# A change to a kernel

A Trainium2 kernel in raw Bass. Each change is traced through the code before it is run; then its result is given, and at the end why.

## The inputs

The reference program's inputs, by name, type and shape:

~~~text
L0_attn_x: float32 [16, 256, 128]
L0_attn_Wq: float32 [128, 128]
L0_attn_bq: float32 [128]
L0_attn_Wk: float32 [2, 128, 128]
L0_attn_bk: float32 [2, 128]
L0_attn_Wv: float32 [2, 128, 128]
L0_attn_bv: float32 [2, 128]
L0_attn_Wo: float32 [128, 128]
L0_attn_bo: float32 [128]
L0_attn_ln_g: float32 [128]
L0_attn_ln_b: float32 [128]
L0_ffn_wqkv: float32 [2, 128, 1536]
L0_ffn_q_scale: float32 [2, 64]
L0_ffn_k_scale: float32 [2, 64]
L0_ffn_wo: float32 [2, 512, 128]
L0_ffn_ln_g: float32 [2, 128]
L0_ffn_ln_b: float32 [2, 128]
L0_ffn_w1: float32 [2, 128, 682]
L0_ffn_b1: float32 [2, 682]
L0_ffn_w2: float32 [2, 341, 128]
L0_ffn_b2: float32 [2, 128]
L1_attn_w_q: float32 [16, 64, 128]
L1_attn_w_k: float32 [16, 64, 128]
L1_attn_w_v: float32 [16, 64, 128]
L1_attn_w_o: float32 [1024, 128]
L1_ffn_Wr: float32 [128, 8]
L1_ffn_W1: float32 [8, 128, 512]
L1_ffn_W2: float32 [8, 512, 128]
~~~

## The kernel

This version passes the check below. Parts that the changes do not touch are left out, as marked.

~~~python
from contextlib import ExitStack
import concourse.bass as bass
from concourse import mybir
F32 = mybir.dt.float32
F32R = mybir.dt.float32r
BF16 = mybir.dt.bfloat16
I32 = mybir.dt.int32
ACT = mybir.ActivationFunctionType
ALU = mybir.AluOpType
AX = mybir.AxisListType.X
P = 128
BANK = 512
C = 6
SEQ, TOK, DIM = 16, 256, 128
TILES = TOK // P
EPS = 1e-5
SILU_SET, LN_EXP_SET, GELU_SET = "silu_and_others", "natural_log_exp_and_others", "gelu_and_others"
LA_H, LA_D = 16, 8
LO_H, LO_D, LAYERS = 8, 64, 2
# ... lines 20 to 22 left out
CA_H, CA_D = 16, 64
EXPERTS, FFN, CAP = 8, 512, 1280
BLK = 512
NBLK = SEQ * TOK // BLK
# ... lines 27 to 29 left out
        self.eng, self.sem, self.per, self.k = eng, sem, per_round, 0
    def at(self, rounds):
        self.before, self.k = rounds * self.per, 0
# ... lines 33 to 65 left out
def linear_attention(nc, M, dram):
    ctx = ExitStack()
    with ctx:
        sb = lambda name, shape, dt=F32: ctx.enter_context(nc.sbuf_tensor(name, shape, dt))
        sem = lambda name: ctx.enter_context(nc.semaphore(name))
        HALF = LA_H * 2 * LA_D
# ... lines 72 to 82 left out
        on = [sb(f"on{u}", [P, TILES, DIM]) for u in range(2)]
        o_fea = [sb(f"o_fea{u}", [P, TOK]) for u in range(2)]
# ... lines 85 to 87 left out
        lnv = [sb(f"lnv{u}", [P, TILES]) for u in range(2)]
# ... lines 89 to 96 left out
        r_var, r_rstd, x1_ready, x1_turned = sem("a_r_var"), sem("a_r_rstd"), sem("a_x1_ready"), sem("a_x1_turned")
# ... lines 98 to 103 left out
        bank = M.bank
# ... lines 105 to 212 left out
        def _(dve):
# ... lines 214 to 217 left out
            def stats(steps, src, u, sig):
                for j in range(TILES):
                    place = steps.done(v.bn_stats(st[u][:, j, :], src[:, j, :]))
# ... lines 221 to 227 left out
            def add_bias(i, n, u):
                dve.wait_ge(kv_made, C + n + 1)
                dve.wait_ge(states, C + n - 1)
                v.tensor_tensor(kv[u][:, :, :], M.psum[:, K0(u):K0(u) + 2, :],
                                M.a_bkv[:, :].unsqueeze(1).broadcast_to([P, 2, 2 * HALF]), ALU.add).then_inc(kv_biased, 1)
# ... lines 233 to 235 left out
            def add_halves(i, n, u):
# ... lines 237 to 239 left out
                v.tensor_scalar(kv[u][:, :, 0:HALF], kv[u][:, :, 0:HALF], 0.5, None, ALU.add).then_inc(halves, 1)
            def gain_and_bias(i, n, u):
                dve.wait_ge(o_turned, C + n + 1)
                v.tensor_scalar(o_fea[u][:, :], bank(Y(u))[:, 0:TOK], M.a_lng[:, :], M.a_lnb[:, :], ALU.mult, ALU.add).then_inc(o_fea_ready, 1)
# ... lines 244 to 264 left out
            def normalise_r(i, n, u):
                dve.wait_ge(r_rstd, C + n + 1)
                normed(r[u], r[u], u, x1_ready)
            def multiply_states(i, n, u):
# ... lines 269 to 271 left out
                v.tensor_tensor(state[u][:, :], bank(X(u))[:, P:2 * P], state0[u][:, :], ALU.mult).then_inc(state_ready, 1)
            def scale_output(i, n, u):
                own_o.at(n)
                dve.wait_ge(out_made, C + n + 1)
                for j in range(TILES):
                    place = own_o.done(v.tensor_tensor(o[u][:, j, :].rearrange("p (h d) -> p h d", d=LA_D),
                                                       bank(Y(u))[:, j * P:(j + 1) * P].rearrange("p (h d) -> p h d", d=LA_D),
                                                       heads_wide(inv[u][:, j, 2 * LA_H:], LA_D), ALU.mult))
                own_o.wait(place)
# ... lines 281 to 313 left out
def over_local(eng, early, pre, step, after, tail, drain, layer):
# ... lines 315 to 331 left out
    body(SEQ - 1, 1, last=True)
    drain(layer, SEQ - 1, 1)
    for h in range(LO_H):
        tail(layer, SEQ - 1, 1, h)
def local_transformer(nc, M, dram):
    ctx = ExitStack()
    with ctx:
        sb = lambda name, shape, dt=F32: ctx.enter_context(nc.sbuf_tensor(name, shape, dt))
        sem = lambda name: ctx.enter_context(nc.semaphore(name))
        INNER = LO_H * LO_D
        CH = INNER // P
        S1 = P + WINDOW
        PW = P + TOK
        tables = sb("b_tables", [P, LAYERS, 4, TILES, LO_D])
        table_scale = sb("b_table_scale", [P, LAYERS, 4, LO_D])
        h_fea = [sb(f"b_h{u}", [P, TOK]) for u in range(2)]
        sq = sb("b_sq", [P, 2 * INNER])
        ss = sb("b_ss", [P, 2 * LO_H])
        ln_ss = sb("b_ln_ss", [P, 2 * LO_H])
        root = sb("b_root", [P, 2 * LO_H])
# ... lines 352 to 359 stand in the diff
        mx = [sb(f"b_mx{p}", [P, TILES]) for p in range(4)]
        neg = [sb(f"b_neg{p}", [P, TILES]) for p in range(4)]
        prob = [sb(f"b_prob{p}", [P, PW]) for p in range(4)]
        prob_t = [sb(f"b_prob_t{p}", [P, PW]) for p in range(2)]
        row_sum = [sb(f"b_row_sum{u}", [P, TILES, LO_H]) for u in range(2)]
        inv_sum = [sb(f"b_inv_sum{e}", [P, TILES, LO_H // 2]) for e in range(2)]
        o = sb("b_o", [P, TILES, INNER])
        o_fea = sb("b_o_fea", [P, CH, TOK])
        h_ffn = [sb(f"b_hf{u}", [P, BLK]) for u in range(2)]
# ... lines 369 to 376 stand in the diff
        h_ready, qk_made, v_made = sem("b_h_ready"), sem("b_qk_made"), sem("b_v_made")
        squared, summed, rooted, v_copied = sem("b_squared"), sem("b_summed"), sem("b_rooted"), sem("b_v_copied")
        k_unit_ready, q_rotated, k_rotated = sem("b_k_unit_ready"), sem("b_q_rotated"), sem("b_k_rotated")
        five_filled, five_read = sem("b_five_filled"), sem("b_five_read")
        two_filled, two_read = sem("b_two_filled"), sem("b_two_read")
# ... lines 382 to 387 stand in the diff
        ag_made, gelued, hid_ready, y_made, ffn_written = (sem("b_" + s) for s in ("ag_made", "gelued", "hid_ready", "y_made", "ffn_written"))
        bank = M.bank
        block = ctx.enter_context(nc.Block())
        tile = lambda l, s, j: (l * SEQ + s) * TILES + j
# ... lines 392 to 401 left out
        FIVE_USES, TWO_USES = SEQ * 7, SEQ * 8
        O_TURNED = 3
        SCORE_BANKS = (3, 4, 7)
        before = lambda h: (-1, 0, -2)[h] if h < 3 else h - 2
# ... lines 406 to 414 left out
        def _(sp):
            sp.dma_start(table_scale[:, :, :, :], dram["b_table_scale"].partition_broadcast(P)).then_inc(table_loaded, 16)
            with sp.Fori(0, LAYERS) as l:
                sp.wait_ge(two_read, C + l * TWO_USES)
                sp.dma_start(wo[:, :, :], dram["b_wo"][bass.ds(l, 1), :, :, :].rearrange("l p c n -> p (l c) n")).then_inc(wo_loaded, 16)
                sp.wait_ge(ffn_written, C + l * NBLK)
# ... lines 421 to 424 left out
        def _(pool):
# ... lines 426 to 430 left out
            pool.wait_ge(tables_ready, 5 + LAYERS)
            def pre(l, s, u, h, first):
                if h == 0:
                    pool.wait_ge(v_made, C + l * SEQ + s - 1)
# ... lines 435 to 437 left out
                    pool.wait_ge(h_ready, C + 2 * (l * SEQ + s) + 1)
                    gate(pool, spare)
                    nc.gpsimd.tensor_copy(h_fea[u][64:P, 1:TOK], M.xb[64:P, l, bass.ds(s * TOK, TOK - 1)]).then_inc(h_ready, 1)
                if h in (3, 6):
                    j = h // 6
                    pool.wait_ge(k_unit_ready, C + tile(l, s, j) + 1)
                    if h == 3:
                        pool.wait_ge(h_ready, C + 2 * (l * SEQ + s) + 2)
# ... lines 446 to 448 left out
                    nc.gpsimd.tensor_tensor(by_head(rot_k[j][:, 0, :]), by_head(k_unit[:, :]), table(l, 2, j), ALU.mult)
                    for t in range(2):
                        last = nc.gpsimd.tensor_tensor(half_heads(rot_k[j][:, 1, :], t), half_heads(k_unit[:, :], 1 - t), table_half(l, 3, j, t), ALU.mult)
                    last.then_inc(k_rotated, 1)
            with pool.Fori(0, LAYERS) as l:
                pool.wait_ge(ffn_written, C + l * NBLK)
                pool.wait_ge(hf_ready, C + 2 * (l * NBLK))
# ... lines 456 to 459 left out
                with pool.Fori(0, NBLK // 2) as i:
                    for u in range(2):
                        b = i * 2 + u
                        pool.wait_ge(centered, C + l * NBLK + b - 1)
                        pool.wait_ge(hf_ready, C + 2 * (l * NBLK + b))
                        gate(pool, spare)
                        nc.gpsimd.tensor_copy(h_ffn[u][0:64, :], M.xb[0:64, 1, bass.ts(b, BLK)]).then_inc(hf_ready, 1)
                        pool.wait_ge(hf_ready, C + 2 * (l * NBLK + b) + 1)
# ... lines 468 to 473 stand in the diff
                pe.sem_inc(s, C)
            mm = nc.tensor.matmul
            five, two = Channel(pe, five_filled, five_read), Channel(pe, two_filled, two_read)
            pe.wait_ge(M.loaded_b, M.LOADED_B)
            turned, o_turned = [None, None], [None]
            def pre(l, s, u, h, first):
# ... lines 480 to 482 left out
                if h in (1, 4):
                    j = h // 4
                    if h == 1:
                        pe.wait_ge(h_ready, C + 2 * (l * SEQ + s) + 2)
                        pe.wait_ge(v_copied, C + l * SEQ + s)
                    pe.wait_ge(q_rotated, C + tile(l, s, j))
                    pe.wait_ge(k_unit_ready, C + tile(l, s, j))
                    for part in range(2):
                        last = mm(bank(part), h_fea[u][:, j * P:(j + 1) * P], M.b_wqkv[:, l, part * INNER:(part + 1) * INNER], start=True, stop=True)
                    last.then_inc(qk_made, 1)
# ... lines 493 to 502 left out
                if h == 7:
# ... lines 504 to 507 left out
                    last.then_inc(v_made, 1)
            def turn(n, g):
                pe.wait_ge(exped, C + n * LO_H + g + 1)
# ... lines 511 to 516 left out
            def weigh(n, u, g):
                pe.wait_ge(five_read if g % 2 == 0 else two_read, C + turned[g % 2])
                if g == 0:
                    pe.wait_ge(v_copied, C + n + 1)
                if g % 4 == 0:
                    pe.wait_ge(scaled, C + 2 * n + g // 4)
# ... lines 523 to 526 left out
                mm(bank(6)[:, at:at + LO_D], prob_t[g % 2][:, 2 * P:3 * P], v_tok[u][:, 1, vc], start=False, stop=True).then_inc(pv_made, 1)
            def step(l, s, u, h, first):
# ... lines 529 to 536 left out
                pe.wait_ge(exped, C + n * LO_H + before(h))
# ... lines 538 to 540 left out
                mm(bank(b)[:, P:P + S1], M.identb[:, :], M.mask_lo1[:, :], start=False, stop=True).then_inc(scored, 1)
# ... lines 542 to 561 left out
            def tail(l, s, u, h):
                n = l * SEQ + s
                if h == 3:
                    pe.wait_ge(scaled, C + 2 * n + 2)
# ... lines 566 to 578 left out
            with pe.Fori(0, LAYERS) as l:
# ... lines 580 to 583 left out
                with pe.Fori(0, NBLK // 2) as i:
                    for u in range(2):
                        b = i * 2 + u
                        pe.wait_ge(hf_ready, C + 2 * (f0 + b) + 2)
# ... lines 588 to 593 left out
                pe.wait_ge(hn_ready, C + f0 + NBLK)
# ... lines 595 to 699 left out
        def _(dve):
# ... lines 701 to 708 left out
            for l in range(LAYERS):
                v.tensor_tensor(tables[:, l, :, :, :], M.rotary[:, :, :, :], table_scale[:, l, :, :].unsqueeze(2).broadcast_to([P, 4, TILES, LO_D]),
                                ALU.mult).then_inc(tables_ready, 1)
            dve.wait_ge(tables_ready, 5 + LAYERS)
            two = Channel(dve, two_filled, two_read)
            own_s, own_k, own_m, own_i, own_h = (Steps(dve, s, 1) for s in (own_squares, own_scale, own_max, own_inv, own_hn))
            def pre(l, s, u, h, first):
# ... lines 716 to 723 left out
                if h in (3, 6):
# ... lines 725 to 730 left out
                    v.tensor_tensor(by_head(k_unit[:, :]), by_head(bank(1)), heads_wide(k_scale[:, :], LO_D), ALU.mult).then_inc(k_unit_ready, 1)
# ... lines 732 to 737 left out
                if h in (5, 7):
                    j = h // 7
                    if h == 5 and first is not None:
                        dve.wait_ge(scored, C + (l * SEQ + s - 1) * LO_H)
                    two.reading()
                    v.tensor_copy(k_fea[u][:, :, j * P:(j + 1) * P], bank(2).rearrange("p (c n) -> p c n", c=CH)).then_inc(two_read, 1)
            def take_turned(n, g):
                two.reading()
                dve.wait_ge(pv_made, C + n * LO_H + g - 1)
                v.tensor_copy(prob_t[1][:, :], bank(2)[:, 0:PW]).then_inc(two_read, 1)
            def scale(n, u, e):
                dve.wait_ge(exped, C + n * LO_H + 4 * e + 4)
                own_i.at(2 * n + e)
                own_i.link(v.reciprocal(inv_sum[e][:, :, :], row_sum[u][:, :, 4 * e:4 * e + 4]))
                dve.wait_ge(pv_made, C + n * LO_H + 4 * e + 4)
# ... lines 753 to 756 left out
                last.then_inc(scaled, 1)
            def step(l, s, u, h, first):
# ... lines 759 to 763 left out
                dve.wait_ge(scored, C + n * LO_H + h + 1)
                dve.wait_ge(exped, C + n * LO_H + h - 3)
                v.tensor_reduce(mx[p][:, 0:1], bank(b)[:, 0:P], AX, ALU.max)
                own_m.link(v.tensor_reduce(mx[p][:, 1:2], bank(b)[:, P:P + S1], AX, ALU.max))
                v.scalar_tensor_tensor(neg[p][:, :], mx[p][:, :], -1.0, q_scale[u][:, :, h], ALU.mult, ALU.mult).then_inc(neg_ready, 1)
# ... lines 769 to 786 left out
            def tail(l, s, u, h):
                if h == 4:
                    two.reading()
                    v.tensor_copy(o_fea[:, :, P:TOK], bank(2).rearrange("p (c n) -> p c n", c=CH)).then_inc(two_read, 1)
# ... lines 791 to 793 left out
            with dve.Fori(0, LAYERS) as l:
# ... lines 795 to 798 left out
                with dve.Fori(0, NBLK // 2) as i:
                    for u in range(2):
# ... lines 801 to 803 left out
                        own_h.link(v.scalar_tensor_tensor(hn[:, bass.ts(b, BLK)], bank(u), cols[:, 0:1], rstd[u][:, :], ALU.mult, ALU.mult))
                        v.tensor_scalar(hn[:, bass.ts(b, BLK)], hn[:, bass.ts(b, BLK)], cols[:, 1:2], None, ALU.add).then_inc(hn_ready, 1)
                with dve.Fori(0, NBLK) as b:
                    dve.wait_ge(y_made, C + f0 + b)
                    for k, (off, w) in enumerate(HID_CUT):
                        dve.wait_ge(gelued, C + 3 * (f0 + b) + k + 1)
                        v.scalar_tensor_tensor(hid[k][0:w, :], bank(2 * k + 1)[0:w, :], cols[0:w, 6 + k:7 + k], gelu[k][0:w, :],
                                               ALU.add, ALU.mult).then_inc(hid_ready, 1)
                    dve.wait_ge(y_made, C + f0 + b + 1)
                    v.scalar_tensor_tensor(M.xb[:, 1, bass.ts(b, BLK)], bank(6), cols[:, 2:3], M.xb[:, 1, bass.ts(b, BLK)],
                                           ALU.add, ALU.add).then_inc(ffn_written, 1)
def causal_attention(nc, M, dram):
    ctx = ExitStack()
    with ctx:
        sb = lambda name, shape, dt=F32: ctx.enter_context(nc.sbuf_tensor(name, shape, dt))
        sem = lambda name: ctx.enter_context(nc.semaphore(name))
        HC = CA_H // 2
        LAG = 2
        V_BANKS = (7, 2, 7, 3)
        HALF = 8 * CA_D
# ... lines 824 to 830 stand in the diff
        prob = [sb(f"c_prob{p}", [P, PW]) for p in range(2)]
        prob_t = [sb(f"c_prob_t{p}", [P, PW]) for p in range(2)]
# ... lines 833 to 846 stand in the diff
        for name in names:
            S[name] = sem("c_" + name)
        bank = M.bank
        block = ctx.enter_context(nc.Block())
        def before_start(eng, names):
            for name in names.split():
                eng.sem_inc(S[name], C)
# ... lines 854 to 858 left out
        def _(pool):
            before_start(pool, "z_ready stored")
            def pre(l, s, u, h, first):
                if h == 10 and first:
                    pool.wait_ge(M.loaded_d, M.LOADED_D)
                    nc.gpsimd.tensor_copy(M.d_w1_hi[:, :, :], M.d_w1[:, :, :]).then_inc(S["w1_high"], 1)
                    pool.wait_ge(S["w1_high"], 1)
                    nc.gpsimd.tensor_tensor(M.d_w1_lo[:, :, :], M.d_w1[:, :, :], M.d_w1_hi[:, :, :].bitcast(F32), ALU.subtract)
                if h == 9:
                    pool.wait_ge(S["z_turned"], C + s)
                    gate(pool, S["spare"])
                    nc.gpsimd.tensor_tensor(z[:, :], M.xb[:, 0, bass.ts(s, TOK)], M.xb[:, 1, bass.ts(s, TOK)], ALU.add).then_inc(S["z_ready"], 1)
            def tail(l, s, u, h):
                if h == 8:
                    pool.wait_ge(S["x3_ready"], C + s + 1)
                    pool.wait_ge(S["x3_fea_ready"], C + s + 1)
                    gate(pool, S["spare"])
                    nc.gpsimd.tensor_copy(M.xb[:, 1, bass.ts(s, TOK)], x3[:, :, :].rearrange("p j c -> p (j c)")).then_inc(S["stored"], 1)
                    nc.gpsimd.tensor_copy(M.xb[:, 0, bass.ts(s, TOK)], x3_fea[:, :]).then_inc(S["stored"], 1)
            over_sequences(pool, CA_H, LAG, pre, lambda *a: None, tail, 0)
        @block.tensor
        def _(pe):
# ... lines 881 to 891 stand in the diff
                    pe.wait_ge(S["z_ready"], C + s + 1)
                    if first is not None:
                        pe.wait_ge(S["logits_read"], C + s - 1)
                        pe.wait_ge(S["v_copied"], C + 4 * s)
                    for j in range(TILES):
                        last = nc.tensor.transpose(bank(7)[:, j * P:(j + 1) * P], z[:, j * P:(j + 1) * P], M.ident[:, :])
                    last.then_inc(S["z_turned"], 1)
                if h == 14:
                    pe.wait_ge(S["x2_ready"], C + s + 1)
                    for j in range(TILES):
                        last = nc.tensor.transpose(bank(7)[:, j * P:(j + 1) * P], x2[u][:, j, :], M.ident[:, :])
                    last.then_inc(S["x2_turned"], 1)
                if h is None or h >= 15:
                    k = 3 if h is None else h - 15
                    if k == 0:
                        pe.wait_ge(S["x2_fea_ready"], C + s + 1)
                    j, e = k // 2, k % 2
                    if k == 1:
                        pe.wait_ge(S["qk_read"], C + s * HC)
                    elif k == 2:
# ... lines 912 to 918 stand in the diff
            def head(l, n, u, h, first, last_seq):
                if h < CA_H:
                    c, rows, b = h // 2, slice((h % 2) * CA_D, (h % 2 + 1) * CA_D), h % 2
                    q_f, k_f = qk[c % 2][rows, 0, :], qk[c % 2][rows, 1, :]
                    pe.wait_ge(S["exped"], C + n * CA_H + h - 1)
                    pe.wait_ge(S["qk_read"], C + n * HC + c + 1)
# ... lines 925 to 927 left out
                    mm(bank(b)[:, 2 * P:PW], M.identb[:, :], M.mask_causal[:, :], start=False, stop=True, skip_group_check=True).then_inc(S["scored"], 1)
                    if h % 2 == 0 and c + 1 < HC:
                        project(n, c + 1, u)
                    if h == 0:
                        pe.wait_ge(S["v_copied"], C + 4 * n + 3)
                g = h - 1
                if 0 <= g < CA_H:
                    b, sig, read = (3, S["even_made"], S["even_read"]) if g % 2 == 0 else (4, S["odd_made"], S["odd_read"])
                    pe.wait_ge(S["exped"], C + n * CA_H + g + 1)
                    pe.wait_ge(read, C + n * HC + g // 2)
                    if g == 0:
                        pe.wait_ge(S["v_copied"], C + 4 * n + 4)
# ... lines 940 to 943 left out
                if 0 <= g < CA_H:
                    pe.wait_ge(S["even_read"] if g % 2 == 0 else S["odd_read"], C + n * HC + g // 2 + 1)
                    if g % 8 == 0:
                        pe.wait_ge(S["scaled"], C + 2 * n + g // 8)
# ... lines 948 to 950 left out
                    mm(bank(6)[:, cut], prob_t[g % 2][:, 2 * P:3 * P], v_tok[u][:, 1, vc], start=False, stop=True).then_inc(S["pv_made"], 1)
            def tail(l, s, u, h):
                if h < 4:
                    j, e = h // 2, h % 2
                    pe.wait_ge(S["scaled"], C + 2 * s + 2)
                    pe.wait_ge(S["o_read"], C + 4 * s + h)
                    if h == 0:
                        pe.wait_ge(S["logits_read"], C + s)
# ... lines 959 to 961 left out
                if h == 4:
                    pe.wait_ge(S["o_read"], C + 4 * s + 4)
                    for j in range(TILES):
                        for c in range(HC):
                            last = mm(bank(7)[:, j * P:(j + 1) * P], o_fea[:, c, j * P:(j + 1) * P], M.c_wo[:, c, :], start=(c == 0), stop=(c == HC - 1))
                    last.then_inc(S["y_made"], 1)
                if h == 8:
                    pe.wait_ge(S["x3_ready"], C + s + 1)
# ... lines 970 to 972 left out
                if h == 9:
                    pe.wait_ge(S["x3_fea_ready"], C + s + 1)
                    for j in range(TILES):
                        last = mm(bank(7)[:, j * EXPERTS:(j + 1) * EXPERTS], x3_fea[:, j * P:(j + 1) * P], M.d_wr[:, :], start=True, stop=True)
                    last.then_inc(S["routed"], 1)
# ... lines 978 to 984 stand in the diff
            def rsqrt(k, s, ready, sig):
                own[k].at(s)
                act.wait_ge(ready, C + s + 1)
                own[k].link(a(lnv[k][:, :], mv[k][:, :, 1], ACT.Ln, bias=M.eps[:, :]))
                a(rstd[k][:, :], lnv[k][:, :], ACT.Exp, scale=-0.5).then_inc(sig, 1)
            def pre(l, s, u, h, first):
                if h == 12:
# ... lines 992 to 998 stand in the diff
                    act.wait_ge(S["v_made"], C + 4 * s + k + 1)
                    a(v_tok[u][:, j, e * HALF:(e + 1) * HALF], bank(V_BANKS[k]), ACT.Copy).then_inc(S["v_copied"], 1)
            def head(l, n, u, h, first, last_seq):
                if h < CA_H:
                    b = h % 2
                    act.wait_ge(S["neg_ready"], C + n * CA_H + h + 1)
                    act.wait_ge(S["pv_made"], C + n * CA_H + h - 2)
                    if h == 0:
                        act.wait_ge(S["scaled"], C + 2 * n - 2)
                    a(prob[b][:, 0:P], bank(b)[:, 0:P], ACT.Exp, bias=neg[b][:, 0:1], accum_out=row_sum[u][:, 0, h:h + 1])
                    a(prob[b][:, P:PW], bank(b)[:, P:PW], ACT.Exp, bias=neg[b][:, 1:2], accum_out=row_sum[u][:, 1, h:h + 1]).then_inc(S["exped"], 1)
                g = h - 1
                if 0 <= g < CA_H and g % 2 == 0:
                    act.wait_ge(S["even_made"], C + n * HC + g // 2 + 1)
                    act.wait_ge(S["pv_made"], C + n * CA_H + g - 1)
                    a(prob_t[0][:, :], bank(3)[:, 0:PW], ACT.Copy).then_inc(S["even_read"], 1)
            def tail(l, s, u, h):
                if h < 4:
# ... lines 1017 to 1020 left out
                    a(o_fea[:, 4 * e:4 * e + 4, j * P:(j + 1) * P], bank(7).rearrange("p (c n) -> p c n", c=4), ACT.Copy).then_inc(S["o_read"], 1)
                if h == 6:
                    rsqrt(1, s, S["r_var"], S["r_rstd"])
                if h == 8:
                    act.wait_ge(S["x3_turned"], C + s + 1)
                    act.wait_ge(S["stored"], C + 2 * s)
                    a(x3_fea[:, :], bank(7)[:, 0:TOK], ACT.Copy).then_inc(S["x3_fea_ready"], 1)
# ... lines 1028 to 1037 stand in the diff
                own_s[k].at(s)
                for j in range(TILES):
                    place = own_s[k].done(v.bn_stats(st[k][:, j, :], src[:, j * P:(j + 1) * P]))
                own_s[k].wait_alone(place)
                v.bn_aggr(mv[k][:, 0, :], st[k][:, 0, :])
                v.bn_aggr(mv[k][:, 1, :], st[k][:, 1, :]).then_inc(sig, 1)
            def normed(k, out, src, sig):
                for j in range(TILES):
                    last = v.tensor_scalar(out[:, j, :], src[:, j * P:(j + 1) * P], mv[k][:, j, 0:1], rstd[k][:, j:j + 1], ALU.subtract, ALU.mult)
                last.then_inc(sig, 1)
            def take(n, c):
                dve.wait_ge(S["qk_made"], C + n * HC + c + 1)
                dve.wait_ge(S["scored"], C + n * CA_H + 2 * c - 2)
                v.tensor_copy(qk[c % 2][:, :, :], bank(2).rearrange("p (w t) -> p w t", w=2)).then_inc(S["qk_read"], 1)
            def pre(l, s, u, h, first):
                if h == 11:
                    dve.wait_ge(S["z_turned"], C + s + 1)
                    stats(0, s, bank(7), S["z_var"])
# ... lines 1056 to 1061 stand in the diff
                if h in (10, CA_H + LAG - 1):
                    e = 0 if h == 10 else 1
                    own_i.at(n)
                    own_i.k = e
                    dve.wait_ge(S["exped"], C + n * CA_H + 8 * e + 8)
                    own_i.link(v.reciprocal(inv_sum[e][:, :, :], row_sum[u][:, :, 8 * e:8 * e + 8]))
                    dve.wait_ge(S["pv_made"], C + n * CA_H + 8 * e + 8)
                    dve.wait_ge(S["o_turned"], C + 4 * n)
                    for j in range(TILES):
                        last = v.tensor_tensor(o[:, j, e * HALF:(e + 1) * HALF].rearrange("p (h d) -> p h d", d=CA_D),
                                               bank(5 + j).rearrange("p (h d) -> p h d", d=CA_D), heads_wide(inv_sum[e][:, j, :], CA_D), ALU.mult)
                    last.then_inc(S["scaled"], 1)
                if h < CA_H:
                    b = h % 2
                    dve.wait_ge(S["scored"], C + n * CA_H + h + 1)
                    dve.wait_ge(S["exped"], C + n * CA_H + h - 1)
                    v.tensor_reduce(neg[b][:, 0:1], bank(b)[:, 0:P], AX, ALU.max, negate=True)
                    v.tensor_reduce(neg[b][:, 1:2], bank(b)[:, P:PW], AX, ALU.max, negate=True).then_inc(S["neg_ready"], 1)
                    if h % 2 == 0 and h // 2 + 1 < HC:
                        take(n, h // 2 + 1)
                g = h - 1
                if 0 <= g < CA_H and g % 2 == 1:
                    dve.wait_ge(S["odd_made"], C + n * HC + g // 2 + 1)
                    dve.wait_ge(S["pv_made"], C + n * CA_H + g - 1)
                    v.tensor_copy(prob_t[1][:, :], bank(4)[:, 0:PW]).then_inc(S["odd_read"], 1)
            def tail(l, s, u, h):
# ... lines 1088 to 1092 left out
                if h == 7:
                    dve.wait_ge(S["r_rstd"], C + s + 1)
                    dve.wait_ge(S["stored"], C + 2 * s)
                    normed(1, x3, r[:, :, :].rearrange("p j c -> p (j c)"), S["x3_ready"])
                if h == 10:
                    dve.wait_ge(S["routed"], C + s + 1)
                    v.tensor_copy(M.logits[:, bass.ts(s, TILES), :], bank(7)[:, 0:TILES * EXPERTS].rearrange("p (j e) -> p j e", j=TILES)).then_inc(S["logits_read"], 1)
            over_sequences(dve, CA_H, LAG, pre, head, tail, 0)
def experts(nc, M, dram):
    ctx = ExitStack()
    with ctx:
        sb = lambda name, shape, dt=F32: ctx.enter_context(nc.sbuf_tensor(name, shape, dt))
        sem = lambda name: ctx.enter_context(nc.semaphore(name))
        KF = FFN // P
        TB = BLK // P
        TOP_BIT = 29
        EARLY = 2
        STEPS = 2
        SEARCH = STEPS * EARLY * EXPERTS
# ... lines 1112 to 1119 left out
        thr, cand, bit, take = (sb(f"d_{s}", [P, EXPERTS], I32) for s in ("thr", "cand", "bit", "take"))
        bit_f, count = sb("d_bit_f", [P, EXPERTS]), sb("d_count", [P, EXPERTS])
        room = sb("d_room", [P, EXPERTS])
        equal_b = sb("d_equal_b", wide, BF16)
# ... lines 1124 to 1139 stand in the diff
        STORE0 = 32
        names = ("shifted exped counted summed equal_ready ranked own h_made h_even h_odd y_made combined var rstd res_ready "
                 "x_high x_split early_h early_y early_gated gates_ready early_sum own_ln own_st own_fin loop spare").split()
        S = {}
# ... lines 1144 to 1146 left out
        H0, Y0 = EARLY * EXPERTS * KF, EARLY * EXPERTS
        bank = M.bank
        block = ctx.enter_context(nc.Block())
        @block.sync
        def _(sp):
            out_v = dram["out"].rearrange("(b s) (j p) c -> b p (s j) c", s=BLK // TOK, p=P)
            with sp.Fori(0, MAIN // 2) as i:
                for u in range(2):
                    sp.wait_ge(S["res_ready"], C + i * 2 + u + 1)
                    sp.dma_start(out_v[bass.ds(i * 2 + u + EARLY, 1), :, :, :].rearrange("b p t c -> p (b t) c"), res[u][:, :, :]).then_inc(stored[u], 16)
            for b in range(EARLY):
                sp.wait_ge(S["res_ready"], C + MAIN + b + 1)
                sp.dma_start(out_v[b, :, :, :], res[b][:, :, :]).then_inc(stored[b], 16)
            for u in range(2):
                sp.wait_ge(stored[u], STORE0 + NBLK // 2 * 16)
        @block.tensor
        def _(pe):
# ... lines 1164 to 1211 left out
            pe.wait_ge(S["early_h"], EARLY * EXPERTS * KF)
            pe.wait_ge(S["early_y"], EARLY * EXPERTS)
            gate(pe, S["spare"])
            def main_block(b, u):
                def up(e):
                    g = b * EXPERTS + e
                    if e == 0:
                        pe.wait_ge(S["x_split"], C + EARLY + b + 1)
# ... lines 1220 to 1241 left out
        def _(act):
# ... lines 1243 to 1247 left out
            a(w_b[:, :, :], w_a[:, :, :], ACT.Exp).then_inc(S["exped"], 1)
            for g in range(EARLY * EXPERTS + 1):
# ... lines 1250 to 1255 left out
                if g > 0:
                    act.wait_ge(S["y_made"], g)
                    a(y_early[(g - 1) // EXPERTS][:, (g - 1) % EXPERTS, :, :].rearrange("p t c -> p (t c)"), bank(4 + (g - 1) % 2), ACT.Copy).then_inc(S["early_y"], 1)
# ... lines 1259 to 1280 left out
        def _(dve):
# ... lines 1282 to 1335 left out
            v.tensor_tensor(gates[:, :, :], gate_w[:, :, :], w_b[:, :, :], ALU.mult).then_inc(S["gates_ready"], 1)
            dve.wait_ge(S["gates_ready"], 1)
            def statistics(n, fin, u):
                own_f.at(n)
                for t in range(TB):
                    place = own_f.done(v.bn_stats(st[u][:, t, :], fin[:, t, :]))
                own_f.wait_alone(place)
# ... lines 1343 to 1351 left out
            with dve.Fori(0, MAIN // 2) as i:
                for u in range(2):
                    b = i * 2 + u
                    own_s.at(b)
                    place = own_s.done(v.tensor_copy(g_blk[u][:, :, :], gates[:, bass.ds((b + EARLY) * TB, TB), :]))
                    def combine(e, place):
# ... lines 1358 to 1360 left out
                        if e == 0:
                            own_s.wait(place)
# ... lines 1363 to 1394 left out
        def _(pool):
            pool.sem_inc(S["x_high"], C)
            pool.sem_inc(S["x_split"], C)
            def split(n, x, u):
# ... lines 1399 to 1402 left out
                nc.gpsimd.tensor_tensor(x_lo[u][:, :], x, x_hi[u][:, :].bitcast(F32), ALU.subtract).then_inc(S["x_split"], 1)
# ... lines 1404 to 1410 left out
            pool.wait_ge(S["early_y"], EARLY * EXPERTS)
            for b in range(EARLY):
                for e in range(EXPERTS):
                    g = b * EXPERTS + e
                    y = y_early[b][:, e, :, :]
                    nc.gpsimd.tensor_tensor(y, y, gates[:, b * TB:(b + 1) * TB, e:e + 1].broadcast_to([P, TB, DIM]), ALU.mult).then_inc(S["early_gated"], 1)
# ... lines 1417 to 1420 left out
                    nc.gpsimd.tensor_tensor(sum_early[b][e % 2][:, :, :], y, prior, ALU.add).then_inc(S["early_sum"], 1)
class Memory:
    pass
def program(nc, dram):
    ctx = ExitStack()
    with ctx:
        sb = lambda name, shape, dt=F32: ctx.enter_context(nc.sbuf_tensor(name, shape, dt))
        sem = lambda name: ctx.enter_context(nc.semaphore(name))
        M = Memory()
        M.psum = ctx.enter_context(nc.psum_tensor("banks", [P, 8, BANK], F32))
        M.bank = lambda b: M.psum[:, b, :]
        M.xb = sb("xb", [P, 2, SEQ * TOK])
        M.ident = sb("ident", [P, P])
        M.head_sum = sb("head_sum", [P, LA_H])
        M.state_mask = sb("state_mask", [P, P])
        M.eps = sb("eps", [P, 1])
        M.a_wkv = sb("a_wkv", [P, 4 * DIM])
        M.a_wq = sb("a_wq", [P, DIM])
        M.a_wo = sb("a_wo", [P, DIM])
        M.a_bkv = sb("a_bkv", [P, 4 * DIM])
        M.a_bo = sb("a_bo", [P, DIM])
        M.a_cols = sb("a_cols", [P, 3])
        M.a_bq, M.a_lng, M.a_lnb = (M.a_cols[:, k:k + 1] for k in range(3))
        M.masks = sb("masks", [P, 4 * P + WINDOW], BF16)
        masks = sb("masks32", [P, 4 * P + WINDOW])
        cuts = [0, P, 2 * P + WINDOW, 3 * P + WINDOW, 4 * P + WINDOW]
        M.mask_lo0, M.mask_lo1, M.mask_causal, M.identb = (M.masks[:, a:b] for a, b in zip(cuts, cuts[1:]))
        M.center, M.mean = sb("center", [P, P]), sb("mean", [P, P])
        M.rotary = sb("rotary", [P, 4, TILES, LO_D])
        M.b_wqkv = sb("b_wqkv", [P, LAYERS, 3 * LO_H * LO_D])
        M.b_wo = sb("b_wo", [P, LO_H * LO_D // P, DIM])
        M.b_w1 = sb("b_w1", [P, 2 * HID])
# ... lines 1453 to 1459 stand in the diff
        M.before = sb("before", [P, P])
        M.logits = sb("logits", [P, NT, EXPERTS])
        M.loaded_c, M.LOADED_C = sem("loaded_c"), 4 * 16
        loaded_a, M.ready_a = sem("loaded_a"), sem("ready_a")
        M.READY_A = 4
        block = nc.Block()
        with block:
            @block.sync
            def _(sp):
                for dst, src in ((M.a_wkv[:, :], dram["a_wkv"]), (M.a_wq[:, :], dram["a_wq"]), (M.ident[:, :], dram["ident"]),
# ... lines 1470 to 1473 left out
                for dst, src in ((M.b_wqkv[:, :, :], dram["b_wqkv"]), (M.rotary[:, :, :, :], dram["rotary"]),
                                 (M.center[:, :], dram["center"]), (M.mean[:, :], dram["mean"])):
                    sp.dma_start(dst, src).then_inc(M.loaded_b, 16)
                for dst, src in ((M.c_w[:, :, :], dram["c_w"]), (M.c_wo[:, :, :], dram["c_wo"]), (M.d_wr[:, :], dram["d_wr"]), (M.before[:, :], dram["before"])):
                    sp.dma_start(dst, src).then_inc(M.loaded_c, 16)
            @block.vector
            def _(dve):
                nc.vector.memset(M.eps[:, :], EPS).then_inc(M.ready_a, 1)
                dve.wait_ge(loaded_a, 10 * 16)
                nc.vector.tensor_tensor(M.a_wkv[:, :].rearrange("p (k c) -> p k c", k=4), M.a_wkv[:, :].rearrange("p (k c) -> p k c", k=4),
                                        M.ident[:, :].unsqueeze(1).broadcast_to([P, 4, DIM]), ALU.add).then_inc(M.ready_a, 1)
                nc.vector.tensor_copy(M.masks[:, :], masks[:, :]).then_inc(M.ready_a, 1)
# ... lines 1486 to 1492 stand in the diff
        causal_attention(nc, M, dram)
        experts(nc, M, dram)
def later_arrays(g, T):
    import numpy as np
    swap = lambda a: np.roll(a, LO_D // 2, -1)
    def by_cut(a, rows):
        out = np.zeros((len(a), P, 3) + a.shape[2:], a.dtype)
# ... lines 1500 to 1506 left out
    chunked = lambda a: a.reshape(a.shape[:-2] + (-1, P, a.shape[-1])).swapaxes(-3, -2)
    return {
        "b_wqkv": g["L0_ffn_wqkv"].transpose(1, 0, 2),
        "b_table_scale": np.stack([qs, swap(qs), ks, swap(ks)], 1),
        "b_wo": chunked(g["L0_ffn_wo"]),
# ... lines 1512 to 1528 left out
    two = lambda a: np.concatenate([a, a], 1)
# ... lines 1530 to 1573 left out
~~~

## The check

Each version is built for the chip and then run in the instruction-level simulator with its race detector on. The run must end, and the outputs must be finite and agree with the reference within bounds. A version can fail by a data race, a semaphore race, a deadlock, NaN or inf, wrong values, a read of memory that it has not written, or a refusal by the build. The simulator fills memory that was never written with NaN and refuses most reads of bytes that still belong to an earlier tile.

## Change 1, to the kernel above

~~~diff
--- before.py
+++ after.py
@@ -352,8 +352,8 @@
         q_scale = [sb(f"b_q_scale{u}", [P, TILES, LO_H]) for u in range(2)]
         k_scale = sb("b_k_scale", [P, LO_H])
         k_unit = sb("b_k_unit", [P, INNER])
-        rot_q = [sb(f"b_rot_q{j}", [P, 2, INNER]) for j in range(TILES)]
-        rot_k = [sb(f"b_rot_k{j}", [P, 2, INNER]) for j in range(TILES)]
+        rot = sb("b_rot", [P, 4 * TILES, INNER])
+        rot_q, rot_k = ([rot[:, (2 * w + j) * 2:(2 * w + j) * 2 + 2, :] for j in range(TILES)] for w in range(2))
         v_tok = [sb(f"b_v{u}", [P, TILES, INNER]) for u in range(2)]
         q_fea = [sb(f"b_q_fea{u}", [P, CH, TOK]) for u in range(2)]
         k_fea = [sb(f"b_k_fea{u}", [P, CH, TOK]) for u in range(2)]
@@ -369,8 +369,8 @@
         c_sq = [sb(f"b_csq{u}", [P, BLK]) for u in range(2)]
         lnv = [sb(f"b_lnv{u}", [P, BLK]) for u in range(2)]
         rstd = [sb(f"b_rstd{u}", [P, BLK]) for u in range(2)]
-        hn = sb("b_hn", [P, SEQ * TOK])
-        gelu = [sb(f"b_gelu{k}", [P, BLK]) for k in range(3)]
+        hn = rot[:, :, :].rearrange("p w n -> p (w n)")
+        gelu = [lnv[0], lnv[1], sb("b_gelu", [P, BLK])]
         hid = [sb(f"b_hid{k}", [P, BLK]) for k in range(3)]
         wo, w1, w2, cols = M.b_wo, M.b_w1, M.b_w2, M.b_cols
         tables_ready, table_loaded = sem("b_tables_ready"), sem("b_table_loaded")
@@ -382,6 +382,7 @@
         scored, neg_ready, exped, pv_made, scaled = sem("b_scored"), sem("b_neg_ready"), sem("b_exped"), sem("b_pv_made"), sem("b_scaled")
         own_squares, own_scale, own_max, own_inv, own_ln = (sem("b_own_" + s) for s in ("squares", "scale", "max", "inv", "ln"))
         spare = sem("b_spare")
+        c_w_steps = sem("b_c_w_steps")
         wo_loaded, ffn_loaded = sem("b_wo_loaded"), sem("b_ffn_loaded")
         hf_ready, centered, csquared, var_made, rstd_ready, hn_ready, own_var, own_hn = (sem("b_" + s) for s in (
             "hf_ready", "centered", "csquared", "var_made", "rstd_ready", "hn_ready", "own_var", "own_hn"))
@@ -468,6 +469,13 @@
                         gate(pool, spare)
                         nc.gpsimd.tensor_copy(h_ffn[u][64:P, :].rearrange("p (s t) -> p s t", t=TOK)[:, :, 1:TOK],
                                               M.xb[64:P, 1, bass.ts(b, BLK)].rearrange("p (s t) -> p s t", t=TOK)[:, :, 0:TOK - 1]).then_inc(hf_ready, 1)
+            pool.wait_ge(M.loaded_c, M.LOADED_C)
+            pool.wait_ge(hf_ready, C + 2 * LAYERS * NBLK)
+            nc.gpsimd.tensor_scalar(M.c_w[:, 0, :], M.c_w[:, 0, :], CA_D ** -0.5, None, ALU.mult).then_inc(c_w_steps, 1)
+            pool.wait_ge(c_w_steps, 1)
+            nc.gpsimd.tensor_copy(M.c_w_hi[:, :, :], M.c_w[:, :, :]).then_inc(c_w_steps, 1)
+            pool.wait_ge(c_w_steps, 2)
+            nc.gpsimd.tensor_tensor(M.c_w_lo[:, :, :], M.c_w[:, :, :], M.c_w_hi[:, :, :].bitcast(F32), ALU.subtract)
         @block.tensor
         def _(pe):
             for s in (qk_made, v_made, five_filled, two_filled, scored, pv_made, centered, var_made, ag_made, y_made):
@@ -824,7 +832,7 @@
         PW = P + TOK
         z = sb("c_z", [P, TOK])
         x2 = [sb(f"c_x2{u}", [P, TILES, DIM]) for u in range(2)]
-        x2_fea = [sb(f"c_x2_fea{u}", [P, TOK]) for u in range(2)]
+        x2_hi, x2_lo = ([sb(f"c_x2_{part}{u}", [P, TOK], F32R) for u in range(2)] for part in ("hi", "lo"))
         v_tok = [sb(f"c_v{u}", [P, TILES, CA_H * CA_D]) for u in range(2)]
         qk = [sb(f"c_qk{p}", [P, 2, TOK]) for p in range(2)]
         neg = [sb(f"c_neg{p}", [P, TILES]) for p in range(2)]
@@ -833,14 +841,14 @@
         row_sum = [sb(f"c_row_sum{u}", [P, TILES, CA_H]) for u in range(2)]
         inv_sum = [sb(f"c_inv_sum{e}", [P, TILES, 8]) for e in range(2)]
         o = sb("c_o", [P, TILES, CA_H * CA_D])
-        o_fea = sb("c_o_fea", [P, HC, TOK])
+        o_fea = M.b_wqkv[:, :, :].rearrange("p l c -> p (l c)")[:, 0:HC * TOK].rearrange("p (c t) -> p c t", c=HC)
         r = sb("c_r", [P, TILES, DIM])
         x3 = sb("c_x3", [P, TILES, DIM])
         x3_fea = sb("c_x3_fea", [P, TOK])
         st, mv = [sb(f"c_st{k}", [P, TILES, 6]) for k in range(2)], [sb(f"c_mv{k}", [P, TILES, 2]) for k in range(2)]
         lnv, rstd = [sb(f"c_lnv{k}", [P, TILES]) for k in range(2)], [sb(f"c_rstd{k}", [P, TILES]) for k in range(2)]
-        names = ("wq_scaled w1_high qk_made qk_read scored neg_ready exped even_made even_read odd_made odd_read pv_made scaled "
-                 "z_ready z_turned z_var z_rstd x2_ready x2_turned x2_fea_ready v_made v_copied "
+        names = ("w1_high qk_made qk_read scored neg_ready exped even_made even_read odd_made odd_read pv_made scaled "
+                 "z_ready z_turned z_var z_rstd x2_ready x2_turned x2_high x2_fea_ready v_made v_copied "
                  "o_turned o_read y_made r_var r_rstd x3_ready x3_turned x3_fea_ready routed logits_read stored "
                  "own_inv own_r own_st own_st2 own_ln own_ln2 spare").split()
         S = {}
@@ -881,11 +889,15 @@
             before_start(pe, "qk_made scored even_made odd_made pv_made z_turned x2_turned v_made o_turned y_made x3_turned routed")
             mm = nc.tensor.matmul
             pe.wait_ge(M.loaded_c, M.LOADED_C)
-            pe.wait_ge(S["wq_scaled"], 1)
+            def in_three(out, a, b):
+                mm(out, a[0], b[1], start=True, stop=False)
+                mm(out, a[0], b[0], start=False, stop=False)
+                return mm(out, a[1], b[0], start=False, stop=True)
             def project(n, c, u):
                 pe.wait_ge(S["qk_read"], C + n * HC + c)
                 for part in range(2):
-                    last = mm(bank(2)[:, part * TOK:(part + 1) * TOK], M.c_w[:, part, c * P:(c + 1) * P], x2_fea[u][:, :], start=True, stop=True)
+                    last = in_three(bank(2)[:, part * TOK:(part + 1) * TOK], [w[:, part, c * P:(c + 1) * P] for w in (M.c_w_hi, M.c_w_lo)],
+                                    [x[u][:, :] for x in (x2_hi, x2_lo)])
                 last.then_inc(S["qk_made"], 1)
             def pre(l, s, u, h, first):
                 if h == 10:
@@ -912,7 +924,8 @@
                         pe.wait_ge(S["v_copied"], C + 4 * s + 1)
                     elif k == 3:
                         pe.wait_ge(S["even_read"], C + s * HC)
-                    mm(bank(V_BANKS[k]), x2_fea[u][:, j * P:(j + 1) * P], M.c_w[:, 2, e * HALF:(e + 1) * HALF], start=True, stop=True).then_inc(S["v_made"], 1)
+                    in_three(bank(V_BANKS[k]), [x[u][:, j * P:(j + 1) * P] for x in (x2_hi, x2_lo)],
+                             [w[:, 2, e * HALF:(e + 1) * HALF] for w in (M.c_w_hi, M.c_w_lo)]).then_inc(S["v_made"], 1)
                 if h is None:
                     pe.wait_ge(S["v_copied"], C + 4 * s + 2)
                     project(s, 0, u)
@@ -978,7 +991,7 @@
             over_sequences(pe, CA_H, LAG, pre, head, tail, 0)
         @block.scalar
         def _(act):
-            before_start(act, "exped even_read z_rstd x2_fea_ready v_copied o_read r_rstd x3_fea_ready")
+            before_start(act, "exped even_read z_rstd x2_high v_copied o_read r_rstd x3_fea_ready")
             a = nc.scalar.activation
             nc.scalar.preload_act_table_set(LN_EXP_SET)
             own = [Steps(act, S["own_ln"], 1), Steps(act, S["own_ln2"], 1)]
@@ -992,7 +1005,7 @@
                     rsqrt(0, s, S["z_var"], S["z_rstd"])
                 if h == 14:
                     act.wait_ge(S["x2_turned"], C + s + 1)
-                    a(x2_fea[u][:, :], bank(7)[:, 0:TOK], ACT.Copy).then_inc(S["x2_fea_ready"], 1)
+                    a(x2_hi[u][:, :], bank(7)[:, 0:TOK], ACT.Copy).then_inc(S["x2_high"], 1)
                 if h is None or h >= 15:
                     k = 3 if h is None else h - 15
                     j, e = k // 2, k % 2
@@ -1028,10 +1041,9 @@
             over_sequences(act, CA_H, LAG, pre, head, tail, 0)
         @block.vector
         def _(dve):
-            before_start(dve, "qk_read neg_ready odd_read scaled z_var x2_ready r_var x3_ready logits_read")
+            before_start(dve, "x2_fea_ready qk_read neg_ready odd_read scaled z_var x2_ready r_var x3_ready logits_read")
             v = nc.vector
             dve.wait_ge(M.loaded_c, M.LOADED_C)
-            v.tensor_scalar(M.c_w[:, 0, :], M.c_w[:, 0, :], CA_D ** -0.5, None, ALU.mult).then_inc(S["wq_scaled"], 1)
             own_i, own_r = Steps(dve, S["own_inv"], 2), Steps(dve, S["own_r"], 1)
             own_s = [Steps(dve, S["own_st"], 3), Steps(dve, S["own_st2"], 3)]
             def stats(k, s, src, sig):
@@ -1056,6 +1068,9 @@
                 if h == 13:
                     dve.wait_ge(S["z_rstd"], C + s + 1)
                     normed(0, x2[u], bank(7), S["x2_ready"])
+                if h == 14:
+                    dve.wait_ge(S["x2_high"], C + s + 1)
+                    v.tensor_tensor(x2_lo[u][:, :], bank(7)[:, 0:TOK], x2_hi[u][:, :].bitcast(F32), ALU.subtract).then_inc(S["x2_fea_ready"], 1)
                 if h is None:
                     take(s, 0)
             def head(l, n, u, h, first, last_seq):
@@ -1124,16 +1139,15 @@
         ones_b, before_b = sb("d_ones_b", [P, P], BF16), sb("d_before_b", [P, P], BF16)
         y_early = [M.d_w1[:, :, :].rearrange("p e (t c) -> p e t c", c=DIM),
                    sb("d_y_early", [P, EXPERTS, TB, DIM])]
-        room_c = M.c_w[:, :, :].rearrange("p w c -> p (w c)")
-        sum_early = [[room_c[:, (2 * b + p) * BLK:(2 * b + p + 1) * BLK].rearrange("p (t c) -> p t c", c=DIM) for p in range(2)]
-                     for b in range(EARLY)]
+        pieces = lambda place: [place[:, k * BLK:(k + 1) * BLK].rearrange("p (t c) -> p t c", c=DIM) for k in range(place.shape[1] // BLK)]
+        *sums, total0, total1 = pieces(M.b_wqkv[:, :, :].rearrange("p l c -> p (l c)"))
+        sum_early, total = [sums[2 * b:2 * b + 2] for b in range(EARLY)], [total0, total1]
+        acc = pieces(M.c_wo[:, :, :].rearrange("p c n -> p (c n)"))
+        res = pieces(M.b_wo[:, :, :].rearrange("p c n -> p (c n)")) + pieces(M.a_wkv[:, :])
         x_hi, x_lo = ([sb(f"d_x_{part}{p}", [P, BLK], F32R) for p in range(2)] for part in ("hi", "lo"))
         hid = [sb(f"d_hid{p}", [P, KF, BLK]) for p in range(2)]
         gates = sb("d_gates", wide)
         g_blk = [sb(f"d_g_blk{p}", [P, TB, EXPERTS]) for p in range(2)]
-        acc = [sb(f"d_acc{p}", [P, TB, DIM]) for p in range(2)]
-        total = [sb(f"d_total{p}", [P, TB, DIM]) for p in range(2)]
-        res = [sb(f"d_res{p}", [P, TB, DIM]) for p in range(2)]
         st, mv = [sb(f"d_st{p}", [P, TB, 6]) for p in range(2)], [sb(f"d_mv{p}", [P, TB, 2]) for p in range(2)]
         lnv, rstd = [sb(f"d_lnv{p}", [P, TB]) for p in range(2)], [sb(f"d_rstd{p}", [P, TB]) for p in range(2)]
         MAIN = NBLK - EARLY
@@ -1453,7 +1467,9 @@
         M.b_w2 = sb("b_w2", [P, 3, DIM])
         M.b_cols = sb("b_cols", [P, 9])
         M.loaded_b, M.LOADED_B = sem("loaded_b"), 4 * 16
-        M.c_w = sb("c_w", [P, 3, CA_H * CA_D])
+        M.d_w1 = sb("d_w1", [P, EXPERTS, FFN])
+        M.c_w = M.d_w1[:, :, :].rearrange("p e f -> p (e f)")[:, 0:3 * CA_H * CA_D].rearrange("p (w c) -> p w c", w=3)
+        M.c_w_hi, M.c_w_lo = (sb(f"c_w_{part}", [P, 3, CA_H * CA_D], F32R) for part in ("hi", "lo"))
         M.c_wo = sb("c_wo", [P, CA_H * CA_D // P, DIM])
         M.d_wr = sb("d_wr", [P, EXPERTS])
         M.ones = sb("ones", [P, P])
@@ -1486,7 +1502,7 @@
                 nc.vector.tensor_tensor(M.a_wq[:, :], M.a_wq[:, :], M.ident[:, :], ALU.add).then_inc(M.ready_a, 1)
         linear_attention(nc, M, dram)
         local_transformer(nc, M, dram)
-        M.d_w1, M.d_w2 = sb("d_w1", [P, EXPERTS, FFN]), sb("d_w2", [P, EXPERTS, FFN // P, DIM])
+        M.d_w2 = sb("d_w2", [P, EXPERTS, FFN // P, DIM])
         M.d_w1_hi, M.d_w1_lo = (sb(f"d_w1_{part}", [P, EXPERTS, FFN], F32R) for part in ("hi", "lo"))
         M.loaded_d, M.LOADED_D = sem("loaded_d"), 3 * 16
         M.d_loads = ((M.ones[:, 0:P], dram["ones"]), (M.d_w1[:, :, :], dram["d_w1"]), (M.d_w2[:, :, :, :], dram["d_w2"]))
~~~

### Trace

1. Hunks in order.
- `rot` [P, 8, 512] replaces four rot tiles, with `rot_q` and `rot_k` as views.
- `hn` becomes a view of `rot`, and `gelu[0..1]` become `lnv[0..1]`.
- New semaphore `c_w_steps`; the pool queue of the local block gains a scale, a copy to `c_w_hi` and a subtract to `c_w_lo`.
- `x2_fea` becomes `x2_hi` and `x2_lo` (F32R). `o_fea` moves onto `M.b_wqkv`. `wq_scaled` goes and `x2_high` comes.
- PE: `in_three` in `project` (bank 2) and in V (banks 7, 2, 7, 3).
- ACT writes `x2_hi`. DVE writes `x2_lo` and now owns `x2_fea_ready`.
- Experts: `sum_early` and `total` go onto `b_wqkv`, `acc` onto `c_wo`, `res` onto `b_wo` and `a_wkv`.
- `M.d_w1` is allocated in `program`, and `M.c_w` is a view of it.

2. View shapes. `rot_q[j]` covers rows 2j..2j+1 (0-1, 2-3); `rot_k[j]` covers 4-5 and 6-7. Flattened, `rot` has 8*512 = 4096 columns, equal to SEQ*TOK. `b_wqkv` has 2*3*512 = 3072 columns; `o_fea` takes 8*256 = 2048, and `pieces` gives 6, so `*sums` has 4 and the totals 2. `c_wo` has 8*128 = 1024, two pieces. `b_wo` has 4*128 = 512 and `a_wkv` 512, so `res` has two. `c_w` needs 3072 of the 4096 columns of `d_w1`. All fit.

3. Can `hn` overwrite rot bytes still being read? The FFN write of `hn` on DVE follows `rstd_ready`, which follows `centered` and `var_made` from PE. PE transposed the last rot tiles before it issued `centered`, and the Trainium skill's TensorE page says matmuls complete in program order. The pool's last rot_k write precedes those transposes through `k_rotated`. In the other direction, layer 1's rot_k writes come after pool's `wait_ge(ffn_written, C + l * NBLK)`: for l=1 that is C+8, reached after y_made of block 7, hence after every PE read of `hn`. New q/k products need `h_ready`, which follows the same pool wait, so rot_q is covered whichever engine writes it. This closes.

4. Can gelu destroy `lnv` too early? The first Gelu needs `ag_made`; PE issues that only after `hn_ready` reaches C+f0+8, and DVE gets there after all `rstd_ready`. So all Exp reads of lnv are finished. Layer 1's Ln writes come after attention of layer 1, which depends on `ffn_written`, after DVE read gelu. It closes.

5. Pool's added tail. `hf_ready` starts at C and takes two increments per block: 2*2*8 = 32, matching `C + 2 * LAYERS * NBLK`, and PE's last wait is C+2*(8+7)+2 = C+32. No deadlock there. `loaded_c` is four DMAs of 16 = 64, queued in the first block. The scale increments `c_w_steps` to 1, a wait, the copy goes to 2, a wait, then the subtract. Only pool uses the semaphore. All operands are SBUF, legal for GpSimd; the d_w1 split uses the same copy and bitcast subtract forms.

6. Who consumes `c_w_lo`, whose writer has no increment? PE in the next block. Does anything order it? The write is in the local block and the read is in the causal block. The printed kernel hands `d_w1_lo` from the causal block to experts by the same end of block, without an increment; the drain of the block itself is not in the printed lines. Likewise the DMA that fills `d_w1` over `c_w` uses `M.d_loads`, defined after `local_transformer` returns, so it cannot be issued before that boundary. In the causal block both printed readers of `c_w`, project and V, now use hi and lo, and the old DVE scaling is removed.

7. `x2_hi`/`x2_lo`. For s=0, PE transposes into bank 7, `x2_turned` = C+1; ACT copies, `x2_high` = C+1; DVE waits C+1, subtracts, `x2_fea_ready` = C+1. PE at h=15, k=0 waits C+1 and only then overwrites bank 7. ACT and DVE reads of bank 7 are thus serial, and so is the PE write. s=8 and s=15 repeat this with C+9 and C+16. Reuse of u after two sequences: the old PE reads precede PE's `x2_turned`, which ACT awaits, and DVE follows ACT. Both semaphores get C from their incrementing engine.

8. Does the extra DVE wait at h=14 close a cycle? ACT's copy needs PE's transpose, which needs `x2_ready` from DVE's h=13. None needs DVE work later than the `x2_lo` instruction, provided the engines share the order of `over_sequences`, as they all call it. No cycle.

9. PSUM groups. `in_three` runs start, middle, stop consecutively on the same region. In bank 2 part 0 finishes before part 1's start clears the bits, so no partial sum is lost. The missing term is lo*lo, negligible. Operands are all F32R and each is written by a rounding producer. The VectorE subtract has one PSUM tensor input, within the rule.

10. Views in experts: `sum_early`, `total`, `acc` and `res` lie on weights last read in earlier blocks; `sum_early` is no longer on `c_w`, so `y_early[0]` on `d_w1` does not collide with it.

11. Space, bytes per partition, with WINDOW at most 128 and HID at most 384. Persistent: 32768 xb, 1092 ident to eps, 5644 a_*, 3840 masks, 1024 center/mean, 2048 rotary, 12288 b_wqkv, 2048 b_wo, 3072 b_w1, 1536 b_w2, 36 cols, 16384 d_w1, 24576 hi/lo, 4096 c_wo, 32 d_wr, 1024 ones/before, 1024 logits: 112532. Local: tables 6144, h 2048, sq 4096, small vectors about 600, k_unit 2048, rot 16384, v/q/k 24576, prob 9216, o and o_fea 8192, h_ffn 4096, c_sq/lnv/rstd 12288, gelu 2048, hid 6144: about 97880. The total is about 210400 against about 212800 (about 208 KiB), about 2.4 KiB left, more than small-tile padding should take. Causal: 112532 + 49152 + about 45700 = 207400. Experts: persistent grows 28672, later d_w1 falls 16384, and acc/total/res drop 12288: net zero.

12. The riskiest new access is the d_w1 DMA over `c_w` together with PE's read of `c_w_lo`; the boundary between the local and causal blocks closes it. The tight local space is second. No fault was found, so the forecast is a pass.

Verdict before the run: it passes the check (chance of passing: 82 in 100).

### Result

The version passed the check.

## Why change 1 passed

A near version failed with a data race:

~~~text
RaceCondition: Serialization hazard (Pool instruction with Q7 core 0 reading SBUF partitions 64-79 then Pool instruction with Q7 core 4 reading SBUF partitions 64-79): the earlier instruction is Pool instruction #336 and engine Pool is only synchronized with Pool instructions through #335 when the current instruction issues; two Q7 cores both reading, or both writing, the same 16 SBUF partitions at the same time can corrupt data and hang the Pool engine (seen on trn2 hardware). Make the Pool engine wait for the earlier instruction's completion before it issues the current one.
Earlier instruction:
[cut]
~~~

From that version to this one:

~~~diff
--- before.py
+++ after.py
@@ -471,4 +471,5 @@
                                               M.xb[64:P, 1, bass.ts(b, BLK)].rearrange("p (s t) -> p s t", t=TOK)[:, :, 0:TOK - 1]).then_inc(hf_ready, 1)
             pool.wait_ge(M.loaded_c, M.LOADED_C)
+            pool.wait_ge(hf_ready, C + 2 * LAYERS * NBLK)
             nc.gpsimd.tensor_scalar(M.c_w[:, 0, :], M.c_w[:, 0, :], CA_D ** -0.5, None, ALU.mult).then_inc(c_w_steps, 1)
             pool.wait_ge(c_w_steps, 1)
~~~

The place most easily broken is the first new Pool instruction, `tensor_scalar(M.c_w[:, 0, :], ...)`. It starts at partition 0, so Q7 core 4 serves partitions 64-79. The Pool copy just before it, `tensor_copy(h_ffn[u][64:P, :]...` from `M.xb[64:P, 1, ...]`, starts at 64, so core 0 serves 64-79. The two touch different bytes, so no data dependency orders them.

The deciding rule comes from the message: two Q7 cores may not both read, or both write, the same 16 partitions at once. The GPSIMD page adds that consecutive Pool instructions are no barrier between cores.

`pool.wait_ge(hf_ready, C + 2 * LAYERS * NBLK)` keeps it right. NBLK is 16*256/512 = 8, so it waits for 2*2*8 = 32 increments, the last of which is the upper-half copy's own `.then_inc(hf_ready, 1)`. Inside the loop, `pool.wait_ge(hf_ready, C + 2 * (l * NBLK + b) + 1)` covers only the lower-half copy of the same block.

The near version lacks just the new wait. Its message puts #336 on core 0 and the later instruction on core 4, with Pool synchronized only through #335. #336 is likely the last upper-half copy, since the operands are cut. `loaded_c` counts DMAs and says nothing about that copy.

The trace in hindsight. The forecast was right. Step 5 handled the deciding line but only for reachability: "matching `C + 2 * LAYERS * NBLK`" and "No deadlock there". The count of 32 is correct. What the wait orders, a start-64 copy against a start-0 instruction, was never asked, and step 12 named another access as riskiest.

Steps 3 and 4 rest on left-out lines for the transposes and for the Ln and Exp chain. Step 6 rests on an undisplayed block drain, and step 11 assumes WINDOW and HID. The pass settles for the checker that the space fits, that the `c_w_lo` handover is ordered and that the `hn`, `gelu` and `o_fea` views do not race. Chip behaviour is not run.

To carry over. When Pool instructions are added after a Pool instruction whose operand starts at another partition, and both read, or both write, the same 16 partitions, check that a wait or an explicit drain covers that earlier instruction's completion, even where the two share no bytes.
